# A change to a kernel

A Trainium2 kernel in raw Bass for eight cores. Each change is traced through the code before it is run; then its result is given, and at the end why.

## The inputs

From the reference program:

~~~python
kernel_name = 'mk_recurrent_d1_jaxref_r4_e6d03b'
_drawn_inputs = setup_inputs
def setup_inputs(seed: int=0):
    np.random.seed(seed)
    _w = jnp.asarray
    def _L0_attn_setup():
        import jax, jax.numpy as jnp
        import numpy as np
        B, S, D = (8, 512, 256)
        key = jax.random.key(seed)
        k1, k2, k3, k4 = jax.random.split(key, 4)
        x = jax.random.normal(k1, (B, S, D), dtype=jnp.float32)
        W0 = jax.random.normal(k2, (D, D), dtype=jnp.float32) / jnp.sqrt(jnp.float32(D))
        Wkv = jax.random.normal(k3, (2 * D, D), dtype=jnp.float32) / jnp.sqrt(jnp.float32(D))
        bkv = jax.random.normal(k4, (2 * D,), dtype=jnp.float32) * 0.01
        eta = jnp.float32(0.1)
        return {'x': x, 'W0': W0, 'Wkv': Wkv, 'bkv': bkv, 'eta': eta}
    _L0_attn_in = _L0_attn_setup()
    def _L0_ffn_setup():
        import jax, jax.numpy as jnp
        import numpy as np
        HIDDEN = 256
        NUM_EXPERTS = 16
        TOP_K = 6
        EPS = 1e-10
        key = jax.random.key(seed)
        k1, k2, k3, k4 = jax.random.split(key, 4)
        tokens = jax.random.normal(k1, (4, 512, HIDDEN), dtype=jnp.float32)
        bound = 1.0 / np.sqrt(HIDDEN)
        router_w = jax.random.uniform(k2, (NUM_EXPERTS, HIDDEN), jnp.float32, -bound, bound)
        router_b = jax.random.uniform(k3, (NUM_EXPERTS,), jnp.float32, -bound, bound)
        expert_w = jax.random.normal(k4, (NUM_EXPERTS, HIDDEN, HIDDEN), dtype=jnp.float32) / np.sqrt(HIDDEN)
        return {'tokens': tokens, 'router_w': router_w, 'router_b': router_b, 'expert_w': expert_w}
    _L0_ffn_in = _L0_ffn_setup()
    _d = {'L0_attn_x': _L0_attn_in['x'], 'L0_attn_W0': _L0_attn_in['W0'], 'L0_attn_Wkv': _L0_attn_in['Wkv'], 'L0_attn_bkv': _L0_attn_in['bkv'], 'L0_attn_eta': _L0_attn_in['eta'], 'L0_ffn_router_w': _L0_ffn_in['router_w'], 'L0_ffn_router_b': _L0_ffn_in['router_b'], 'L0_ffn_expert_w': _L0_ffn_in['expert_w']}
    _x0 = _d['L0_attn_x']
    _d['L0_attn_x'] = jax.random.normal(jax.random.fold_in(jax.random.key(seed), 1), (8, 1024, 256), dtype=_x0.dtype)
    del _x0
    return _d
def setup_inputs(seed=0):
    import zlib
    import numpy as np
    out = dict(_drawn_inputs(seed))
    spreads = {}
    factors = {'L0_attn_bkv': 200.0}
    for name, (base, spread) in spreads.items():
        noise = np.random.default_rng([zlib.crc32(name.encode()), seed]).standard_normal(out[name].shape)
        drawn = base * np.exp(spread * noise) if base else spread * noise
        out[name] = jnp.asarray(drawn.astype(out[name].dtype))
    for name, factor in factors.items():
        out[name] = (out[name] * factor).astype(out[name].dtype)
    return out
~~~

## The kernel

This version passes the check below. Parts that the changes do not touch are left out, as marked.

~~~python
import concourse.bass as bass
from concourse import mybir
from contextlib import ExitStack
FP32 = mybir.dt.float32
FP16 = mybir.dt.float16
INT32 = mybir.dt.int32
ALU = mybir.AluOpType
ACT = mybir.ActivationFunctionType
AX = mybir.AxisListType
P = 128
CORES = 8
BATCH, STEPS, D = 8, 1024, 256
COLS = D // CORES
CHUNKS = STEPS * BATCH // P
CHUNK_STEPS = P // BATCH
HALVES = D // P
EXPERTS, TOP_K = 16, 6
VR = COLS + EXPERTS
LN_EPS, EPS = 1e-5, 1e-10
X_SCALE = 256.0
W_TOP = 16384.0
EXPONENT = 0x7F800000
MAGIC = 0x5F3759DF
LOWEST = -3.4028234663852886e38
GROUP = 4
PAIRS = 48
GROUP_SPANS = [(n, n + GROUP) for n in range(0, PAIRS, GROUP)] + [(n, n + 2) for n in range(PAIRS, CHUNKS, 2)]
GROUPS = len(GROUP_SPANS)
GROUP_OF = [g for g, (a, b) in enumerate(GROUP_SPANS) for _ in range(a, b)]
GROUP_END = [b - 1 for _, b in GROUP_SPANS]
NORM_GROUPS = [(0, 2), (2, 8)] + [(n, n + 8) for n in range(8, CHUNKS, 8)]
NEWTON_STEPS = 3
EARLY_OPS = 3 * NEWTON_STEPS
EARLY_NORMS = 2
NORM_GROUP_OF = [n for n, (a, b) in enumerate(NORM_GROUPS) for _ in range(a, b)]
NORM, TURN, GRAM, SQUARE, PROD4 = 5, 4, 3, 2, 1
EXPERT_ITER = [j + (j < CHUNKS - 1) for j in range(CHUNKS)]
MARKED, CHOSEN, GATES = 1, 2, 3
GATE_ITER = [max(GROUP_END[GROUP_OF[j]] + GATES, j + (GROUP + GATES - 1 if j < PAIRS - GROUP else
                                                      GATES + 2 if j < PAIRS else GATES + 1))
             for j in range(CHUNKS)]
DIRECT = CHUNKS - 2
SUM_ITER = [GATE_ITER[j] + (j < DIRECT) for j in range(CHUNKS)]
SILU_ITER = [SUM_ITER[j] + 1 for j in GROUP_END]
BESIDE = [CHUNKS - 5, CHUNKS - 3]
LAST_ITER = CHUNKS - 1
STATS_ITER = [0 if j < 14 else 1 if j < 16 else j // GROUP * GROUP - 14 + j % GROUP // 2 for j in range(CHUNKS)]
X_RING = 8
Z_RING = 10
S_RING = 6
G_RING = 3
E_BANKS = 2
N2T = P - 16
FULL_M = 72
def program(nc, x_in, state_in, expert_in, bias_in, out):
    ctx = ExitStack()
    with ctx:
        def sb(name, shape, dt=FP32):
            return ctx.enter_context(nc.sbuf_tensor(name, shape, dt))
        def pb(name, shape):
            return ctx.enter_context(nc.psum_tensor(name, shape, FP32))
        def sem(name):
            return ctx.enter_context(nc.semaphore(name))
# ... lines 64 to 80 left out
        power = sb("power", [P, EXPERTS])
        rpower = sb("rpower", [P, EXPERTS])
        w_scale = sb("w_scale", [P, EXPERTS])
        unscale = sb("unscale", [P, EXPERTS])
# ... lines 85 to 118 left out
        rdenom = sb("rdenom", [P, G_RING, GROUP])
        total = sb("total", [P, G_RING, GROUP])
        acc = sb("acc", [P, G_RING, GROUP])
        racc = sb("racc", [P, G_RING, GROUP])
        factor = sb("factor", [P, G_RING, GROUP])
        eps_term = sb("eps_term", [P, CHUNKS])
        gate = sb("gate", [P, CHUNKS, EXPERTS])
        z_raw = sb("z_raw", [P, Z_RING, EXPERTS, COLS])
        prod = sb("prod", [P, 3, EXPERTS, COLS])
        pair = sb("pair", [P, 3, EXPERTS // 2, COLS])
        z_sum = sb("z_sum", [P, CHUNKS, COLS])
        z = sb("z", [P, G_RING, GROUP, COLS])
        y = sb("y", [P, G_RING, GROUP, COLS])
        th = sb("th", [P, G_RING, GROUP, COLS])
        silu2 = sb("silu2", [P, G_RING, GROUP, COLS])
        sg = sb("sg", [P, G_RING, GROUP, COLS])
        result = z_sum
        t_bank = pb("t_bank", [P, HALVES, D])
        gram_bank = pb("gram_bank", [P, 512])
        power_bank = pb("power_bank", [P, 512])
# ... lines 139 to 204 left out
        err_done = sem("err_done")
        err_ready = sem("err_ready")
        grad_done = sem("grad_done")
        state_ready = sem("state_ready")
        experts_done = sem("experts_done")
        experts_ready = sem("experts_ready")
        gated = sem("gated")
        gated_beside = sem("gated_beside")
        paired = sem("paired")
        summed = sem("summed")
        marked = sem("marked")
        shifted_l = sem("shifted_l")
        ex_ready = sem("ex_ready")
        replaced = sem("replaced")
        route = [sem(f"route{n}") for n in range(G_RING)]
        sel_scaled = sem("sel_scaled")
        gate_ready = sem("gate_ready")
        eps_ready = sem("eps_ready")
        z_ready = sem("z_ready")
        last_z_ready = sem("last_z_ready")
        y_ready = sem("y_ready")
        th_ready = sem("th_ready")
        silu_ready = sem("silu_ready")
        sg_ready = sem("sg_ready")
        out_ready = sem("out_ready")
        state = state_vr[:, :, 0:COLS]
        resid, value = rvl[:, :, 0:COLS], rvl[:, :, COLS:2 * COLS]
        logit, marked_logit = rvl[:, :, 2 * COLS:COLS + VR], rvl[:, :, 2 * COLS:]
        ROUTE, GUESS, NEWTON = 9, 5, 4 * NEWTON_STEPS
        def of(g):
            return slice(*GROUP_SPANS[g])
        def size(g):
            return GROUP_SPANS[g][1] - GROUP_SPANS[g][0]
        def end(g):
            return GROUP_SPANS[g][1]
        def chunk(j):
            return 0 <= j < CHUNKS
        G56, G58, G60, G62 = range(GROUPS - 4, GROUPS)
        def gated_by_vector(j):
            return j + 1 - sum(n <= j for n in BESIDE)
        def experts_at(k):
            return [j for j in range(CHUNKS) if EXPERT_ITER[j] == k]
        def group_after(k, lag):
            return [g for g in range(GROUPS) if GROUP_END[g] + lag == k]
        block = ctx.enter_context(nc.Block())
        @block.sync
        def _(sp):
            for n, (a, b) in enumerate(x_parts):
                if n == 1:
                    sp.wait_ge(small_loaded, 32)
                if n == 2:
                    sp.wait_ge(w_loaded, 16)
                sp.dma_start(x_all[:, a:b, :], x_in[:, a:b, :]).then_inc(x_loaded[n], 16)
            for g in range(GROUPS):
                sp.wait_ge(out_ready, g + 1)
                sp.dma_start(out[:, of(g), :], result[:, of(g), :]).then_inc(stored, 16)
            sp.wait_ge(stored, 16 * GROUPS)
        @block.gpsimd
        def _(pool):
            nc.gpsimd.memset(ident[:], 0.0).then_inc(pool_blank, 1)
            nc.gpsimd.memset(masks[:], 1.0).then_inc(pool_blank, 1)
            pool.wait_ge(pool_blank, 2)
            nc.gpsimd.affine_select(out=ident[:], in_=ident[:], compare_op=ALU.not_equal, fill=1.0, base=0,
                                    pattern=[[-1, P]], channel_multiplier=1).then_inc(ident_ready, 1)
# ... lines 269 to 276 left out
            for t in (m2, m4, prod8):
                nc.gpsimd.memset(t[:], 0.0).then_inc(zeros_ready, 1)
            nc.gpsimd.memset(ones[:], 1.0).then_inc(zeros_ready, 1)
            nc.gpsimd.memset(rvl[:, :, COLS + VR:], LOWEST).then_inc(zeros_ready, 1)
            def scaled_weights(h):
                pool.wait_ge(scale_step, 7)
                wide = w_scale[:].unsqueeze(2).broadcast_to([P, EXPERTS, COLS])
                nc.gpsimd.tensor_tensor(w_sq[:, h], w_raw[:, h], wide, ALU.mult).then_inc(w_scaled, 1)
            def low_weights(h):
                pool.wait_ge(w_scaled, h + 1)
                pool.wait_ge(w_high, h + 1)
                nc.gpsimd.tensor_tensor(w_lo[:, h], w_sq[:, h], w_hi[:, h], ALU.subtract).then_inc(w_low, 1)
            def newton_step(n, i):
                c, base = slice(*NORM_GROUPS[n]), NEWTON * (n - EARLY_NORMS) + 4 * i
                up = X_SCALE if i == NEWTON_STEPS - 1 else 1.0
                if i == 0:
                    pool.wait_ge(guess_step, GUESS * (n + 1))
                else:
                    pool.wait_ge(newton, base)
                nc.gpsimd.tensor_tensor(squared[:, i, c], root[i][:, c], root[i][:, c], ALU.mult).then_inc(newton, 1)
                pool.wait_ge(newton, base + 1)
                nc.gpsimd.tensor_tensor(scaled[:, i, c], squared[:, i, c], neg_half_v[:, c],
                                        ALU.mult).then_inc(newton, 1)
                pool.wait_ge(newton, base + 2)
                nc.gpsimd.tensor_scalar(correct[:, i, c], scaled[:, i, c], up, 1.5 * up, ALU.mult,
                                        ALU.add).then_inc(newton, 1)
                pool.wait_ge(newton, base + 3)
                nc.gpsimd.tensor_tensor(root[i + 1][:, c], root[i][:, c], correct[:, i, c],
                                        ALU.mult).then_inc(newton, 1)
                if i == NEWTON_STEPS - 1:
                    pool.wait_ge(newton, base + 4)
                    nc.gpsimd.tensor_tensor(shift[:, c], neg_mean[:, c], rstd[:, c], ALU.mult).then_inc(shift_ready, 1)
            def low_part(j):
                pool.wait_ge(xt_ready, 2 * (j + 1))
                r = j % X_RING
                nc.gpsimd.tensor_tensor(xt_lo[:, r].rearrange("p h t -> p (h t)"), xt[:, r].rearrange("p h t -> p (h t)"),
                                        xt_hi[:, r].rearrange("p h t -> p (h t)"), ALU.subtract).then_inc(lo_ready, 1)
            def first_factor(j):
                pool.wait_ge(m1_ready, j + 1)
                if j >= S_RING:
                    pool.wait_ge(err_done, j - S_RING + 1)
                nc.gpsimd.affine_select(out=s0[:, j % S_RING, :], in_=m1[:, j % 2, 1, :], compare_op=ALU.not_equal,
                                        fill=1.0, base=0, pattern=[[-1, P]],
                                        channel_multiplier=1).then_inc(first_ready, 1)
            def gate_beside(j):
                pool.wait_ge(experts_ready, j + 1)
                pool.wait_ge(gate_ready, GROUP_OF[j] + 1)
                pool.wait_ge(paired, j - 2)
                nc.gpsimd.tensor_tensor(prod[:, j % 3], z_raw[:, j % Z_RING],
                                        gate[:, j, :].unsqueeze(2).broadcast_to([P, EXPERTS, COLS]),
                                        ALU.mult).then_inc(gated_beside, 1)
            def pairs(j):
                if j in BESIDE:
                    pool.wait_ge(gated_beside, BESIDE.index(j) + 1)
                else:
                    pool.wait_ge(gated, gated_by_vector(j))
                if j >= 3:
                    pool.wait_ge(summed, j - 2)
                half = EXPERTS // 2
                nc.gpsimd.tensor_tensor(pair[:, j % 3].rearrange("p e c -> p (e c)"),
                                        prod[:, j % 3, 0:half].rearrange("p e c -> p (e c)"),
                                        prod[:, j % 3, half:].rearrange("p e c -> p (e c)"),
                                        ALU.add).then_inc(paired, 1)
            def shift_logits(g):
                pool.wait_ge(top_ready, end(g))
                if g >= G_RING:
                    pool.wait_ge(ex_ready, g - G_RING + 1)
                nc.gpsimd.tensor_tensor(shift_l[:, g % G_RING, 0:size(g)], logit[:, of(g), :],
                                        top[:, of(g), 0:1].broadcast_to([P, size(g), EXPERTS]),
                                        ALU.subtract).then_inc(shifted_l, 1)
            def unscaled_choice(g):
                pool.wait_ge(route[g % G_RING], ROUTE * (g // G_RING) + 1)
                if g >= G_RING:
                    pool.wait_ge(gate_ready, g - G_RING + 1)
                nc.gpsimd.tensor_tensor(sel_u[:, g % G_RING, 0:size(g)], sel[:, g % G_RING, 0:size(g)],
                                        unscale[:].unsqueeze(1).broadcast_to([P, size(g), EXPERTS]),
                                        ALU.mult).then_inc(sel_scaled, 1)
            def before_silu(g):
                pool.wait_ge(summed, end(g))
                pool.wait_ge(eps_ready, g + 1)
                if g >= G_RING:
                    pool.wait_ge(silu_ready, g - G_RING + 1)
                nc.gpsimd.tensor_tensor(z[:, g % G_RING, 0:size(g)], z_sum[:, of(g), :],
                                        eps_term[:, of(g)].unsqueeze(2).broadcast_to([P, size(g), COLS]),
                                        ALU.add).then_inc(z_ready, 1)
            def readout(g):
                pool.wait_ge(err_ready, end(g))
                if g >= G_RING:
                    pool.wait_ge(sg_ready, g - G_RING + 1)
                nc.gpsimd.tensor_tensor(y[:, g % G_RING, 0:size(g)], err[:, of(g), :], value[:, of(g), :],
                                        ALU.add).then_inc(y_ready, 1)
            def output(g):
                pool.wait_ge(sg_ready, g + 1)
                nc.gpsimd.tensor_tensor(result[:, of(g), :], sg[:, g % G_RING, 0:size(g)], x_all[:, of(g), 0:COLS],
                                        ALU.add).then_inc(out_ready, 1)
            low_part(0)
            low_part(1)
            first_factor(0)
            scaled_weights(0)
            first_factor(1)
            scaled_weights(1)
# ... lines 378 to 383 left out
            for k in range(1, LAST_ITER):
                for g in group_after(k, MARKED):
                    shift_logits(g)
                if chunk(k + SQUARE):
                    first_factor(k + SQUARE)
                for g in group_after(k, CHOSEN):
                    unscaled_choice(g)
                for j in range(DIRECT):
                    if GATE_ITER[j] == k:
                        pairs(j)
                if chunk(k + TURN):
                    low_part(k + TURN)
                for g in range(GROUPS):
                    if SILU_ITER[g] == k:
                        before_silu(g)
                        readout(g)
                for g in range(GROUPS):
                    if SILU_ITER[g] + 1 == k:
                        output(g)
                for n in range(EARLY_NORMS, len(NORM_GROUPS)):
                    for i in range(NEWTON_STEPS):
                        if STATS_ITER[NORM_GROUPS[n][1] - 1] + (i if n > EARLY_NORMS else 1) == k:
                            newton_step(n, i)
            gate_beside(CHUNKS - 5)
            unscaled_choice(G60)
            shift_logits(G62)
            pairs(CHUNKS - 5)
            before_silu(G56)
            readout(G56)
            unscaled_choice(G62)
            pairs(CHUNKS - 4)
            gate_beside(CHUNKS - 3)
            before_silu(G58)
            readout(G58)
            pairs(CHUNKS - 3)
            output(G56)
            readout(G60)
            readout(G62)
            before_silu(G60)
            output(G58)
            output(G60)
            output(G62)
        @block.scalar
        def _(act):
            act.dma_start(bias_eta[:], bias_in.broadcast_to([P, VR + 1])).then_inc(small_loaded, 16)
            act.dma_start(state_raw[:], state_in).then_inc(small_loaded, 16)
            act.dma_start(w_raw[:], expert_in).then_inc(w_loaded, 16)
            def weight_squares():
                act.wait_ge(w_loaded, 16)
                nc.scalar.activation(w_sq[:].rearrange("p h e c -> p (h e c)"),
                                     w_raw[:].rearrange("p h e c -> p (h e c)"), ACT.Square).then_inc(w_squared, 1)
            def normalize(j):
                act.wait_ge(shift_ready, NORM_GROUP_OF[j] + 1)
                if NORM_GROUP_OF[j] < EARLY_NORMS:
                    act.wait_ge(early_rstd, NORM_GROUP_OF[j] + 1)
                if j >= X_RING:
                    act.wait_ge(grad_done, j - X_RING + 1)
                nc.scalar.activation(xs[:, j % X_RING, :], x_all[:, j, :], ACT.Identity, bias=shift[:, j:j + 1],
                                     scale=rstd[:, j:j + 1]).then_inc(xn_ready, 1)
            def experts_out(j):
                act.wait_ge(experts_done, j + 1)
                if j >= Z_RING:
                    act.wait_ge(gated, j - Z_RING + 1)
                nc.scalar.activation(z_raw[:, j % Z_RING], e_bank[j % E_BANKS][:], ACT.Copy).then_inc(experts_ready, 1)
            def turned_out(j):
                act.wait_ge(turned, j + 1)
                r = j % X_RING
                if j >= X_RING:
                    act.wait_ge(experts_done, j - X_RING + 1)
                    act.wait_ge(mem_done, j - X_RING + 1)
                nc.scalar.activation(xt_hi[:, r], t_ps, ACT.Copy).then_inc(xt_ready, 1)
                nc.scalar.activation(xt[:, r], t_ps, ACT.Copy).then_inc(xt_ready, 1)
            def squares_out(j):
                act.wait_ge(sq_done, j + 1)
                if j >= 2:
                    act.wait_ge(p4_done, j - 1)
                nc.scalar.activation(m2[0:sq_w, j % 2, P:P + sq_w], n2_ps, ACT.Copy).then_inc(n2_ready, 1)
            def turned_squares_out(j):
                act.wait_ge(sq_turned, j + 1)
                nc.scalar.activation(m2[:, j % 2, 0:sq_w], m2_ps, ACT.Copy).then_inc(m2_ready, 1)
            def fourths_out(j):
                act.wait_ge(p4_done, j + 1)
                if j >= 2:
                    act.wait_ge(prod12_done, j - 1)
                nc.scalar.activation(m4[:, j % 2, 0:p4_w], p4_ps, ACT.Copy).then_inc(m4_ready, 1)
            def product4_out(j):
                act.wait_ge(prod4_done, j + 1)
                if j >= 2:
                    act.wait_ge(prod8_done, j - 1)
                nc.scalar.activation(prod4[0:96, j % 2, :], prod4_ps[0:96, 32:96], ACT.Copy).then_inc(prod4_kept, 1)
            def eighths_out(j):
                act.wait_ge(prod8_done, j + 1)
                if j >= 2:
                    act.wait_ge(prod12_done, j - 1)
                nc.scalar.activation(prod8[0:64, j % 2, :], prod8_ps[:, 32:64], ACT.Copy).then_inc(eighths_ready, 1)
            def error_out(j):
                act.wait_ge(err_done, j + 1)
                nc.scalar.activation(err[:, j, :], err_ps, ACT.Copy).then_inc(err_ready, 1)
            def exponent(g):
                act.wait_ge(shifted_l, g + 1)
                if g >= G_RING:
                    act.wait_ge(route[g % G_RING], ROUTE * (g // G_RING - 1) + 3)
                nc.scalar.activation(ex[:, g % G_RING, 0:size(g)], shift_l[:, g % G_RING, 0:size(g)], ACT.Exp).then_inc(ex_ready, 1)
            def tanh(g):
                if g < G62:
                    act.wait_ge(z_ready, g + 1)
                else:
                    act.wait_ge(last_z_ready, 1)
                if g >= G_RING:
                    act.wait_ge(silu_ready, g - G_RING + 1)
                nc.scalar.activation(th[:, g % G_RING, 0:size(g)], z[:, g % G_RING, 0:size(g)], ACT.Tanh, scale=0.5).then_inc(th_ready, 1)
            weight_squares()
            normalize(0)
            normalize(1)
            turned_out(0)
            turned_out(1)
            act.wait_ge(zeros_ready, 5)
            squares_out(0)
            turned_squares_out(0)
            fourths_out(0)
# ... lines 504 to 553 left out
        def _(dve):
            steps = [0]
            def link(ins):
                steps[0] += 1
                ins.then_inc(setup_step, 1)
                dve.wait_ge(setup_step, steps[0])
            def scaled_masks():
                dve.wait_ge(small_loaded, 32)
                link(nc.vector.tensor_scalar(neg_g[:], bias_eta[:, VR:], -2.0 / (BATCH * D * X_SCALE * X_SCALE), None,
                                             ALU.mult))
                dve.wait_ge(masks_ready, 2)
                nc.vector.tensor_scalar(masks[:], masks[:], neg_g[:], None, ALU.mult).then_inc(masks_scaled, 1)
            def first_state():
                w0, w_value = state_raw[:, :, 0:COLS], state_raw[:, :, COLS:2 * COLS]
                nc.vector.tensor_scalar(state_vr[:, :, COLS:], state_raw[:, :, COLS:], 1.0 / X_SCALE, None,
                                        ALU.mult).then_inc(vr_ready, 1)
                link(nc.vector.tensor_tensor(w0, w0, w_value, ALU.subtract))
                nc.vector.tensor_scalar(state, w0, 1.0 / X_SCALE, None, ALU.mult).then_inc(state_ready, 1)
                nc.vector.tensor_scalar(signed_bias[:, 0:COLS], bias_eta[:, 0:COLS], -1.0, None,
                                        ALU.mult).then_inc(bias_ready, 1)
                nc.vector.tensor_copy(signed_bias[:, COLS:], bias_eta[:, 0:VR]).then_inc(bias_ready, 1)
            def newton_op(n, m):
# ... lines 576 to 585 left out
                else:
                    ins = nc.vector.scalar_tensor_tensor(out=to[:, c], in0=scaled[:, i, c], scalar=1.5,
                                                         in1=root[i][:, c], op0=ALU.add, op1=ALU.mult)
                ins.then_inc(early_newton, 1)
            def scaled_deviations(n):
                c = slice(*NORM_GROUPS[n])
                dve.wait_ge(early_newton, EARLY_OPS * (n + 1))
                nc.vector.tensor_scalar(rstd[:, c], unscaled_rstd[:, c], X_SCALE, None, ALU.mult).then_inc(early_rstd, 1)
                nc.vector.scalar_tensor_tensor(out=shift[:, c], in0=neg_mean[:, c], scalar=X_SCALE,
                                               in1=unscaled_rstd[:, c], op0=ALU.mult,
                                               op1=ALU.mult).then_inc(shift_ready, 1)
            def weight_norms():
                dve.wait_ge(w_squared, 1)
                nc.vector.tensor_reduce(sq_part[:], w_sq[:].rearrange("p h e c -> p e h c"), AX.XY,
                                        ALU.add).then_inc(sq_ready, 1)
            def scale_op(m):
                if m == 0:
                    dve.wait_ge(norm_done, 1)
                else:
                    dve.wait_ge(scale_step, min(m, 5))
                if m == 0:
                    ins = nc.vector.tensor_scalar(clamped[:], norm_ps, 2.0 ** -40, None, ALU.max)
                elif m == 1:
                    ins = nc.vector.tensor_scalar(halved[:], clamped[:].bitcast(INT32), 1, None,
                                                  ALU.logical_shift_right)
                elif m == 2:
                    ins = nc.vector.tensor_scalar(shifted[:], halved[:], float(129 << 22), None, ALU.add)
                elif m == 3:
                    ins = nc.vector.tensor_scalar(power[:].bitcast(INT32), shifted[:], EXPONENT, None, ALU.bitwise_and)
                elif m == 4:
                    ins = nc.vector.reciprocal(rpower[:], power[:])
                elif m == 5:
                    ins = nc.vector.tensor_scalar(w_scale[:], rpower[:], W_TOP, None, ALU.mult)
                else:
                    ins = nc.vector.tensor_scalar(unscale[:], power[:], 1.0 / (W_TOP * X_SCALE), None, ALU.mult)
                ins.then_inc(scale_step, 1)
            def high_weights(h):
                dve.wait_ge(scale_step, 7)
                wide = w_scale[:].unsqueeze(2).broadcast_to([P, EXPERTS, COLS])
                nc.vector.tensor_tensor(w_hi[:, h], w_raw[:, h], wide, ALU.mult).then_inc(w_high, 1)
            def statistics(j):
                dve.wait_ge(x_loaded[[a <= j < b for a, b in x_parts].index(True)], 16)
                if j >= 8:
                    dve.wait_ge(mv_ready, j - 7)
                nc.vector.bn_stats(stats[:, j % 8, :], x_all[:, j, :]).then_inc(stats_ready, 1)
            def mean_and_variance(j):
                dve.wait_ge(stats_ready, j + 1)
                nc.vector.bn_aggr(mv[:, j, :], stats[:, j % 8, :]).then_inc(mv_ready, 1)
            def guesses(n):
                c, base = slice(*NORM_GROUPS[n]), GUESS * n
                dve.wait_ge(mv_ready, NORM_GROUPS[n][1])
                nc.vector.tensor_scalar(vare[:, c], mv[:, c, 1], LN_EPS, None, ALU.add).then_inc(guess_step, 1)
                nc.vector.tensor_scalar(neg_half_v[:, c], mv[:, c, 1], LN_EPS, -0.5, ALU.add,
                                        ALU.mult).then_inc(guess_step, 1)
                nc.vector.tensor_scalar(neg_mean[:, c], mv[:, c, 0], -1.0, None, ALU.mult).then_inc(guess_step, 1)
                dve.wait_ge(guess_step, base + 1)
                nc.vector.tensor_scalar(half_bits[:, c], vare[:, c].bitcast(INT32), 1, None,
                                        ALU.logical_shift_right).then_inc(guess_step, 1)
                dve.wait_ge(guess_step, base + 4)
                nc.vector.tensor_scalar(root[0][:, c].bitcast(INT32), half_bits[:, c], -1.0, float(MAGIC), ALU.mult,
                                        ALU.add).then_inc(guess_step, 1)
            def masked_gram(j):
                dve.wait_ge(gram_done, j + 1)
                if j == 0:
                    dve.wait_ge(masks_scaled, 1)
                if j >= 2:
                    dve.wait_ge(sq_done, j - 1)
                    dve.wait_ge(first_ready, j - 1)
                nc.vector.tensor_tensor(m1[:, j % 2], gram_ps.unsqueeze(1).broadcast_to([P, 2, P]), masks[:],
                                        ALU.mult).then_inc(m1_ready, 1)
            def top_logits(j):
                dve.wait_ge(resid_ready, j + 1)
                nc.vector.max(top[:, j, :], logit[:, j, :]).then_inc(top_ready, 1)
            def second_factor(j):
                dve.wait_ge(p4_done, j + 1)
                r = j % S_RING
                nc.vector.tensor_tensor(s0[0:112, r, 16:P], s0[0:112, r, 16:P], p4s_ps[0:112, :],
                                        ALU.add).then_inc(s2_ready, 1)
            def third_factor(j):
                dve.wait_ge(prod4_kept, j + 1)
                r = j % S_RING
                nc.vector.tensor_tensor(s0[0:96, r, 32:P], s0[0:96, r, 32:P], prod4_ps[0:96, :],
                                        ALU.add).then_inc(s4_ready, 1)
            def fourth_factor(j):
                dve.wait_ge(prod12_done, j + 1)
                r = j % S_RING
                nc.vector.tensor_tensor(s0[0:64, r, 64:P], s0[0:64, r, 64:P], prod8_ps,
                                        ALU.add).then_inc(s0_ready, 1)
            def residual(j):
                dve.wait_ge(mem_done, j + 1)
                if j == 0:
                    dve.wait_ge(bias_ready, 2)
                nc.vector.tensor_tensor(rvl[:, j, 0:COLS + VR], mem_ps, signed_bias[:], ALU.add).then_inc(resid_ready, 1)
            def update(j):
                dve.wait_ge(grad_done, j + 1)
                dve.wait_ge(state_ready, j + 1)
                nc.vector.scalar_tensor_tensor(out=state, in0=grad_ps.rearrange("p (h c) -> p h c", h=HALVES),
                                               scalar=neg_g[:], in1=state, op0=ALU.mult,
                                               op1=ALU.add).then_inc(state_ready, 1)
            def gate_experts(j):
                dve.wait_ge(experts_ready, j + 1)
                dve.wait_ge(gate_ready, GROUP_OF[j] + 1)
                if 3 <= j < DIRECT + 3:
                    dve.wait_ge(paired, j - 2)
                if j >= DIRECT + 3:
                    dve.wait_ge(summed, j - 2)
                nc.vector.tensor_tensor(prod[:, j % 3], z_raw[:, j % Z_RING],
                                        gate[:, j, :].unsqueeze(2).broadcast_to([P, EXPERTS, COLS]),
                                        ALU.mult).then_inc(gated, 1)
            def sum_experts(j):
                if j < DIRECT:
                    dve.wait_ge(paired, j + 1)
                    terms = pair[:, j % 3]
                else:
                    dve.wait_ge(gated, gated_by_vector(j))
                    terms = prod[:, j % 3]
                nc.vector.tensor_reduce(z_sum[:, j, :], terms.rearrange("p e c -> p c e"), AX.X,
                                        ALU.add).then_inc(summed, 1)
            def mark(g):
                dve.wait_ge(top_ready, end(g))
                nc.vector.memset(top[:, of(g), TOP_K:8], LOWEST).then_inc(marked, 1)
            def replace(j):
                g = GROUP_OF[j]
                dve.wait_ge(marked, g + 1)
                if g >= G_RING:
                    dve.wait_ge(route[g % G_RING], ROUTE * (g // G_RING - 1) + 1)
                nc.vector.match_replace(rest[:, g % G_RING, j - GROUP_SPANS[g][0], :], top[:, j, :], marked_logit[:, j, :],
                                        LOWEST).then_inc(replaced, 1)
            def choose(g):
                r, n = g % G_RING, size(g)
                dve.wait_ge(replaced, end(g))
                dve.wait_ge(ex_ready, g + 1)
                if g >= G_RING:
                    dve.wait_ge(sel_scaled, g - G_RING + 1)
                nc.vector.scalar_tensor_tensor(out=sel[:, r, 0:n], in0=rest[:, r, 0:n, 0:EXPERTS], scalar=LOWEST,
                                               in1=ex[:, r, 0:n], op0=ALU.is_equal, op1=ALU.mult).then_inc(route[g % G_RING], 1)
            def both_sums(g):
                r, n = g % G_RING, size(g)
                dve.wait_ge(route[g % G_RING], ROUTE * (g // G_RING) + 1)
                nc.vector.tensor_reduce(sel_sum[:, r, 0:n], sel[:, r, 0:n], AX.X, ALU.add).then_inc(route[g % G_RING], 1)
                nc.vector.tensor_reduce(ex_sum[:, r, 0:n], ex[:, r, 0:n], AX.X, ALU.add).then_inc(route[g % G_RING], 1)
            def denominator(g):
                r, n = g % G_RING, size(g)
                dve.wait_ge(route[g % G_RING], ROUTE * (g // G_RING) + 3)
                nc.vector.scalar_tensor_tensor(out=denom[:, r, 0:n], in0=ex_sum[:, r, 0:n], scalar=EPS,
                                               in1=sel_sum[:, r, 0:n], op0=ALU.mult, op1=ALU.add).then_inc(route[g % G_RING], 1)
            def one_over_denominator(g):
                r, n = g % G_RING, size(g)
                dve.wait_ge(route[g % G_RING], ROUTE * (g // G_RING) + 4)
                nc.vector.reciprocal(rdenom[:, r, 0:n], denom[:, r, 0:n]).then_inc(route[g % G_RING], 1)
            def weights_total(g):
                r, n = g % G_RING, size(g)
                dve.wait_ge(route[g % G_RING], ROUTE * (g // G_RING) + 5)
                nc.vector.tensor_tensor(total[:, r, 0:n], sel_sum[:, r, 0:n], rdenom[:, r, 0:n],
                                        ALU.mult).then_inc(route[g % G_RING], 1)
            def guarded_total(g):
                r, n = g % G_RING, size(g)
                dve.wait_ge(route[g % G_RING], ROUTE * (g // G_RING) + 6)
                nc.vector.tensor_scalar(acc[:, r, 0:n], total[:, r, 0:n], EPS, None, ALU.max).then_inc(route[g % G_RING], 1)
                nc.vector.tensor_scalar(eps_term[:, of(g)], total[:, r, 0:n], EPS, None,
                                        ALU.mult).then_inc(eps_ready, 1)
            def one_over_total(g):
                r, n = g % G_RING, size(g)
                dve.wait_ge(route[g % G_RING], ROUTE * (g // G_RING) + 7)
                nc.vector.reciprocal(racc[:, r, 0:n], acc[:, r, 0:n]).then_inc(route[g % G_RING], 1)
            def gate_factor(g):
                r, n = g % G_RING, size(g)
                dve.wait_ge(route[g % G_RING], ROUTE * (g // G_RING) + 8)
                nc.vector.tensor_tensor(factor[:, r, 0:n], rdenom[:, r, 0:n], racc[:, r, 0:n],
                                        ALU.mult).then_inc(route[g % G_RING], 1)
            def gates(g):
                r, n = g % G_RING, size(g)
                dve.wait_ge(route[g % G_RING], ROUTE * (g // G_RING) + 9)
                dve.wait_ge(sel_scaled, g + 1)
                nc.vector.tensor_tensor(gate[:, of(g), :], sel_u[:, r, 0:n],
                                        factor[:, r, 0:n].unsqueeze(2).broadcast_to([P, n, EXPERTS]),
                                        ALU.mult).then_inc(gate_ready, 1)
            def silu(g):
                r, n = g % G_RING, size(g)
                dve.wait_ge(th_ready, g + 1)
                if g >= G_RING:
                    dve.wait_ge(sg_ready, g - G_RING + 1)
                nc.vector.scalar_tensor_tensor(out=silu2[:, r, 0:n], in0=th[:, r, 0:n], scalar=1.0, in1=z[:, r, 0:n],
                                               op0=ALU.add, op1=ALU.mult).then_inc(silu_ready, 1)
            def sum_before_silu(g):
                dve.wait_ge(summed, end(g))
                dve.wait_ge(eps_ready, g + 1)
                dve.wait_ge(silu_ready, g - G_RING + 1)
                nc.vector.tensor_tensor(z[:, g % G_RING, 0:size(g)], z_sum[:, of(g), :],
                                        eps_term[:, of(g)].unsqueeze(2).broadcast_to([P, size(g), COLS]),
                                        ALU.add).then_inc(last_z_ready, 1)
            def product(g):
                r, n = g % G_RING, size(g)
                dve.wait_ge(silu_ready, g + 1)
                dve.wait_ge(y_ready, g + 1)
                if g >= G_RING:
                    dve.wait_ge(out_ready, g - G_RING + 1)
                nc.vector.scalar_tensor_tensor(out=sg[:, r, 0:n], in0=silu2[:, r, 0:n], scalar=0.5, in1=y[:, r, 0:n],
                                               op0=ALU.mult, op1=ALU.mult).then_inc(sg_ready, 1)
            statistics(0)
            statistics(1)
            mean_and_variance(0)
            mean_and_variance(1)
            guesses(0)
            for m in range(EARLY_OPS):
                newton_op(0, m)
            scaled_deviations(0)
            scaled_masks()
# ... lines 794 to 830 left out
            for k in range(1, LAST_ITER):
# ... lines 832 to 844 left out
                for j in range(CHUNKS):
                    if GATE_ITER[j] == k:
                        gate_experts(j)
                if chunk(k + PROD4):
                    third_factor(k + PROD4)
                for g in finished:
                    silu(g)
                for g in routed:
                    both_sums(g)
                top_logits(k)
                for g in routed:
                    denominator(g)
                for j in fresh:
                    statistics(j)
                for g in routed:
                    one_over_denominator(g)
                for g in finished:
                    product(g)
                for j in fresh:
                    mean_and_variance(j)
                for g in routed:
                    weights_total(g)
                for j in fresh:
                    if j + 1 == NORM_GROUPS[NORM_GROUP_OF[j]][1]:
                        guesses(NORM_GROUP_OF[j])
                for g in routed:
                    guarded_total(g)
# ... lines 872 to 890 left out
            fourth_factor(CHUNKS - 1)
            denominator(G60)
            residual(CHUNKS - 1)
            one_over_denominator(G60)
            weights_total(G60)
            top_logits(CHUNKS - 1)
            guarded_total(G60)
            mark(G62)
            one_over_total(G60)
            replace(CHUNKS - 2)
            replace(CHUNKS - 1)
            gate_factor(G60)
            choose(G62)
            gates(G60)
            both_sums(G62)
            gate_experts(CHUNKS - 4)
            denominator(G62)
            sum_experts(CHUNKS - 5)
            one_over_denominator(G62)
            silu(G56)
            weights_total(G62)
            product(G56)
            guarded_total(G62)
            sum_experts(CHUNKS - 4)
            one_over_total(G62)
            gate_factor(G62)
            gates(G62)
            gate_experts(CHUNKS - 2)
            silu(G58)
            gate_experts(CHUNKS - 1)
            product(G58)
            sum_experts(CHUNKS - 3)
            sum_experts(CHUNKS - 2)
            sum_experts(CHUNKS - 1)
            sum_before_silu(G62)
            silu(G60)
            product(G60)
            silu(G62)
            product(G62)
        @block.tensor
        def _(pe):
            def transposes(j):
                pe.wait_ge(xn_ready, j + 1)
                if j >= 1:
                    pe.wait_ge(xt_ready, 2 * j)
                for h in range(HALVES):
                    last = nc.tensor.transpose(t_bank[:, h, 0:P], xs[:, j % X_RING, h * P:(h + 1) * P], ident[:])
                last.then_inc(turned, 1)
            def keep_warm(n):
                for _ in range(n):
                    nc.tensor.matmul(e_bank[0][:, 0:4, :], ident[:], ident[:], start=True, stop=True)
            def norms():
                pe.wait_ge(zeros_ready, 5)
                pe.wait_ge(sq_ready, 1)
                nc.tensor.matmul(norm_ps, ones[:], sq_part[:], start=True, stop=True).then_inc(norm_done, 1)
# ... lines 946 to 957 left out
            def squares(j):
                pe.wait_ge(m1_ready, j + 1)
                if j >= 1:
                    pe.wait_ge(m4_ready, j)
                m, mt = m1[:, j % 2, 0, :], m1[:, j % 2, 1, :]
                nc.tensor.matmul(n2_ps, m[:, 0:sq_w], mt[:, 16:P], start=True, stop=True).then_inc(sq_done, 1)
            def turned_squares(j):
                pe.wait_ge(n2_ready, j + 1)
                nc.tensor.transpose(m2_ps, m2[0:sq_w, j % 2, N2T:N2T + P], ident[0:sq_w, 0:sq_w]).then_inc(sq_turned, 1)
            def fourths(j):
                pe.wait_ge(m2_ready, j + 1)
                pe.wait_ge(first_ready, j + 1)
                if j >= 1:
                    pe.wait_ge(s4_ready, j)
                sq, sqt = m2[:, j % 2, 0:P], m2[:, j % 2, N2T:N2T + P]
                nc.tensor.matmul(p4_ps, sqt, sq[:, 0:p4_w], start=True, stop=True)
                nc.tensor.matmul(p4s_ps[0:112, :], sq[:, 0:112], s0[:, j % S_RING, 16:P], start=True,
                                 stop=True).then_inc(p4_done, 1)
            def product4(j):
                pe.wait_ge(m4_ready, j + 1)
                pe.wait_ge(s2_ready, j + 1)
                nc.tensor.matmul(prod4_ps[0:96, :], m4[:, j % 2, 0:96], s0[:, j % S_RING, 32:P], start=True,
                                 stop=True).then_inc(prod4_done, 1)
            def product8(j):
                pe.wait_ge(prod4_kept, j + 1)
                if j >= 1:
                    pe.wait_ge(s0_ready, j)
                nc.tensor.matmul(eighth_ps, m4[0:96, j % 2, 0:FULL_M], prod4[0:96, j % 2, :], start=True,
                                 stop=True).then_inc(prod8_done, 1)
            def product12(j):
                pe.wait_ge(eighths_ready, j + 1)
                nc.tensor.matmul(prod12_ps, m4[0:96, j % 2, 0:FULL_M], prod8[0:96, j % 2, :], start=False, stop=True,
                                 skip_group_check=True).then_inc(prod12_done, 1)
            def memory(j):
                pe.wait_ge(state_ready, j + 1)
                if j == 0:
                    pe.wait_ge(vr_ready, 1)
                for h in range(HALVES):
                    last = nc.tensor.matmul(mem_ps, xt[:, j % X_RING, h, :], state_vr[:, h, :], start=(h == 0),
                                            stop=(h == HALVES - 1))
                last.then_inc(mem_done, 1)
            def errors(j):
                pe.wait_ge(s0_ready, j + 1)
                pe.wait_ge(resid_ready, j + 1)
                nc.tensor.matmul(err_ps, s0[:, j % S_RING, :], resid[:, j, :], start=True,
                                 stop=True).then_inc(err_done, 1)
            def gradient(j):
                pe.wait_ge(err_ready, j + 1)
                for h in range(HALVES):
                    last = nc.tensor.matmul(grad_ps[:, h * COLS:(h + 1) * COLS],
                                            xs[:, j % X_RING, h * P:(h + 1) * P], err[:, j, :], start=True, stop=True)
                last.then_inc(grad_done, 1)
            def experts(j, part):
# ... lines 1011 to 1020 left out
                if part == 5:
                    ins.then_inc(experts_done, 1)
            pe.wait_ge(ident_ready, 1)
            keep_warm(12)
# ... lines 1025 to 1089 left out
def kernel(L0_attn_x, L0_attn_W0, L0_attn_Wkv, L0_attn_bkv, L0_attn_eta, L0_ffn_router_w, L0_ffn_router_b,
# ... lines 1091 to 1094 left out
    def turned(a, core, axis):
        a = np.asarray(a)
        head, tail = np.split(a, [core * COLS], axis=axis)
        return np.concatenate([tail, head], axis=axis)
    def halves(w):
        return np.ascontiguousarray(w.reshape(HALVES, P, -1).transpose(1, 0, 2))
# ... lines 1101 to 1117 left out
    args = [nc.dram_tensor(n, a.shape, mybir.dt.from_np(a.dtype), kind="ExternalInput").ap()
            for n, a in in_maps[0].items()]
    out = nc.dram_tensor("out_rows", (P, CHUNKS, COLS), FP32, kind="ExternalOutput").ap()
# ... lines 1121 to 1125 left out
~~~

## The check

Each version is built for the chip and then run in the instruction-level simulator with its race detector on. The run must end, and the outputs must be finite and agree with the reference within bounds. A version can fail by a data race, a semaphore race, a deadlock, NaN or inf, wrong values, a read of memory that it has not written, or a refusal by the build. The simulator fills memory that was never written with NaN and refuses most reads of bytes that still belong to an earlier tile. The race detector takes semaphore waits and drains, with what follows from them, as order. Queue order serves between TensorE's matmuls and transposes, except in the row-tile case below; on another engine it does not order a compute instruction's write after an earlier compute instruction's read, whatever the distance. It also counts as data races, when nothing orders them, two engines on one PSUM bank and 32-partition quadrant, reads included; two matmuls from different row tiles of one tiling mode into one bank and quadrant; and two Pool instructions in which different Q7 cores both read or both write the same 16 partitions, the cores being counted from each operand's start partition. A wait on an engine's compute instruction covers its earlier compute instructions. Most reads of SBUF or PSUM bytes last written under another tensor's name are refused, padding included.

## Change 1, to the kernel above

~~~diff
--- before.py
+++ after.py
@@ -40,6 +40,7 @@
                                                       GATES + 2 if j < PAIRS else GATES + 1))
              for j in range(CHUNKS)]
 DIRECT = CHUNKS - 2
+QUARTERED = CHUNKS - 6
 SUM_ITER = [GATE_ITER[j] + (j < DIRECT) for j in range(CHUNKS)]
 SILU_ITER = [SUM_ITER[j] + 1 for j in GROUP_END]
 BESIDE = [CHUNKS - 5, CHUNKS - 3]
@@ -126,6 +127,7 @@
         z_raw = sb("z_raw", [P, Z_RING, EXPERTS, COLS])
         prod = sb("prod", [P, 3, EXPERTS, COLS])
         pair = sb("pair", [P, 3, EXPERTS // 2, COLS])
+        quad = sb("quad", [P, 3, EXPERTS // 4, COLS])
         z_sum = sb("z_sum", [P, CHUNKS, COLS])
         z = sb("z", [P, G_RING, GROUP, COLS])
         y = sb("y", [P, G_RING, GROUP, COLS])
@@ -211,6 +213,7 @@
         gated = sem("gated")
         gated_beside = sem("gated_beside")
         paired = sem("paired")
+        quartered = sem("quartered")
         summed = sem("summed")
         marked = sem("marked")
         shifted_l = sem("shifted_l")
@@ -330,13 +333,24 @@
                     pool.wait_ge(gated_beside, BESIDE.index(j) + 1)
                 else:
                     pool.wait_ge(gated, gated_by_vector(j))
-                if j >= 3:
+                if 3 <= j < QUARTERED + 3:
+                    pool.wait_ge(quartered, j - 2)
+                if j >= QUARTERED + 3:
                     pool.wait_ge(summed, j - 2)
                 half = EXPERTS // 2
                 nc.gpsimd.tensor_tensor(pair[:, j % 3].rearrange("p e c -> p (e c)"),
                                         prod[:, j % 3, 0:half].rearrange("p e c -> p (e c)"),
                                         prod[:, j % 3, half:].rearrange("p e c -> p (e c)"),
                                         ALU.add).then_inc(paired, 1)
+            def quarters(j):
+                pool.wait_ge(paired, j + 1)
+                if j >= 3:
+                    pool.wait_ge(summed, j - 2)
+                fourth = EXPERTS // 4
+                nc.gpsimd.tensor_tensor(quad[:, j % 3].rearrange("p e c -> p (e c)"),
+                                        pair[:, j % 3, 0:fourth].rearrange("p e c -> p (e c)"),
+                                        pair[:, j % 3, fourth:].rearrange("p e c -> p (e c)"),
+                                        ALU.add).then_inc(quartered, 1)
             def shift_logits(g):
                 pool.wait_ge(top_ready, end(g))
                 if g >= G_RING:
@@ -365,6 +379,13 @@
                     pool.wait_ge(sg_ready, g - G_RING + 1)
                 nc.gpsimd.tensor_tensor(y[:, g % G_RING, 0:size(g)], err[:, of(g), :], value[:, of(g), :],
                                         ALU.add).then_inc(y_ready, 1)
+            def product(g):
+                r, n = g % G_RING, size(g)
+                pool.wait_ge(silu_ready, g + 1)
+                pool.wait_ge(y_ready, g + 1)
+                if g >= G_RING:
+                    pool.wait_ge(out_ready, g - G_RING + 1)
+                nc.gpsimd.tensor_tensor(sg[:, r, 0:n], silu2[:, r, 0:n], y[:, r, 0:n], ALU.mult).then_inc(sg_ready, 1)
             def output(g):
                 pool.wait_ge(sg_ready, g + 1)
                 nc.gpsimd.tensor_tensor(result[:, of(g), :], sg[:, g % G_RING, 0:size(g)], x_all[:, of(g), 0:COLS],
@@ -393,12 +414,17 @@
                         pairs(j)
                 if chunk(k + TURN):
                     low_part(k + TURN)
+                for j in range(QUARTERED):
+                    if GATE_ITER[j] == k:
+                        quarters(j)
                 for g in range(GROUPS):
                     if SILU_ITER[g] == k:
                         before_silu(g)
                         readout(g)
                 for g in range(GROUPS):
                     if SILU_ITER[g] + 1 == k:
+                        product(g)
+                    if SILU_ITER[g] + 2 == k:
                         output(g)
                 for n in range(EARLY_NORMS, len(NORM_GROUPS)):
                     for i in range(NEWTON_STEPS):
@@ -416,12 +442,16 @@
             before_silu(G58)
             readout(G58)
             pairs(CHUNKS - 3)
+            product(G56)
             output(G56)
             readout(G60)
             readout(G62)
             before_silu(G60)
+            product(G58)
             output(G58)
+            product(G60)
             output(G60)
+            product(G62)
             output(G62)
         @block.scalar
         def _(act):
@@ -491,7 +521,7 @@
                     act.wait_ge(last_z_ready, 1)
                 if g >= G_RING:
                     act.wait_ge(silu_ready, g - G_RING + 1)
-                nc.scalar.activation(th[:, g % G_RING, 0:size(g)], z[:, g % G_RING, 0:size(g)], ACT.Tanh, scale=0.5).then_inc(th_ready, 1)
+                nc.scalar.activation(th[:, g % G_RING, 0:size(g)], z[:, g % G_RING, 0:size(g)], ACT.Tanh).then_inc(th_ready, 1)
             weight_squares()
             normalize(0)
             normalize(1)
@@ -617,7 +647,7 @@
                 elif m == 5:
                     ins = nc.vector.tensor_scalar(w_scale[:], rpower[:], W_TOP, None, ALU.mult)
                 else:
-                    ins = nc.vector.tensor_scalar(unscale[:], power[:], 1.0 / (W_TOP * X_SCALE), None, ALU.mult)
+                    ins = nc.vector.tensor_scalar(unscale[:], power[:], 0.5 / (W_TOP * X_SCALE), None, ALU.mult)
                 ins.then_inc(scale_step, 1)
             def high_weights(h):
                 dve.wait_ge(scale_step, 7)
@@ -693,7 +723,10 @@
                                         gate[:, j, :].unsqueeze(2).broadcast_to([P, EXPERTS, COLS]),
                                         ALU.mult).then_inc(gated, 1)
             def sum_experts(j):
-                if j < DIRECT:
+                if j < QUARTERED:
+                    dve.wait_ge(quartered, j + 1)
+                    terms = quad[:, j % 3]
+                elif j < DIRECT:
                     dve.wait_ge(paired, j + 1)
                     terms = pair[:, j % 3]
                 else:
@@ -742,7 +775,7 @@
                 r, n = g % G_RING, size(g)
                 dve.wait_ge(route[g % G_RING], ROUTE * (g // G_RING) + 6)
                 nc.vector.tensor_scalar(acc[:, r, 0:n], total[:, r, 0:n], EPS, None, ALU.max).then_inc(route[g % G_RING], 1)
-                nc.vector.tensor_scalar(eps_term[:, of(g)], total[:, r, 0:n], EPS, None,
+                nc.vector.tensor_scalar(eps_term[:, of(g)], total[:, r, 0:n], 0.5 * EPS, None,
                                         ALU.mult).then_inc(eps_ready, 1)
             def one_over_total(g):
                 r, n = g % G_RING, size(g)
@@ -774,14 +807,6 @@
                 nc.vector.tensor_tensor(z[:, g % G_RING, 0:size(g)], z_sum[:, of(g), :],
                                         eps_term[:, of(g)].unsqueeze(2).broadcast_to([P, size(g), COLS]),
                                         ALU.add).then_inc(last_z_ready, 1)
-            def product(g):
-                r, n = g % G_RING, size(g)
-                dve.wait_ge(silu_ready, g + 1)
-                dve.wait_ge(y_ready, g + 1)
-                if g >= G_RING:
-                    dve.wait_ge(out_ready, g - G_RING + 1)
-                nc.vector.scalar_tensor_tensor(out=sg[:, r, 0:n], in0=silu2[:, r, 0:n], scalar=0.5, in1=y[:, r, 0:n],
-                                               op0=ALU.mult, op1=ALU.mult).then_inc(sg_ready, 1)
             statistics(0)
             statistics(1)
             mean_and_variance(0)
@@ -858,8 +883,6 @@
                     statistics(j)
                 for g in routed:
                     one_over_denominator(g)
-                for g in finished:
-                    product(g)
                 for j in fresh:
                     mean_and_variance(j)
                 for g in routed:
@@ -909,7 +932,6 @@
             one_over_denominator(G62)
             silu(G56)
             weights_total(G62)
-            product(G56)
             guarded_total(G62)
             sum_experts(CHUNKS - 4)
             one_over_total(G62)
@@ -918,15 +940,12 @@
             gate_experts(CHUNKS - 2)
             silu(G58)
             gate_experts(CHUNKS - 1)
-            product(G58)
             sum_experts(CHUNKS - 3)
             sum_experts(CHUNKS - 2)
             sum_experts(CHUNKS - 1)
             sum_before_silu(G62)
             silu(G60)
-            product(G60)
             silu(G62)
-            product(G62)
         @block.tensor
         def _(pe):
             def transposes(j):
~~~

### Trace

1. The diff in order:
 - Constant `QUARTERED = CHUNKS - 6` = 58.
 - Buffer `quad` [P, 3, 4, 32] and semaphore `quartered`.
 - `pairs` waits on `quartered` or `summed`; new Pool `quarters` writes `quad`.
 - New Pool `product` writes `sg`, increments `sg_ready`.
 - Pool loop: `quarters` after `low_part`; `product` at `SILU_ITER[g] + 1`; `output` moved to `SILU_ITER[g] + 2`.
 - Pool tail: four `product` calls added.
 - `tanh` loses `scale=0.5`; `unscale` and `eps_term` are halved.
 - `sum_experts` reads `quad` for j < 58.
 - Vector loses `product`, its loop calls and four tail calls.

2. Constants. CHUNKS = 1024*8/128 = 64, LAST_ITER = 63, so `range(1, LAST_ITER)` runs k = 1..62. Groups: 12 spans of 4 for n = 0..44, then 8 spans of 2 for 48..62, so GROUPS = 20. G56, G58, G60, G62 are 16, 17, 18, 19. Group 15 is (54, 56), group end 55.

3. Do the halved scales still give the same function? `unscale` halves `sel_u`, hence `gate`, hence `z_sum`. `eps_term` is halved too, so both `before_silu` and `sum_before_silu` form z/2. `tanh` then takes tanh(z/2) with no scale, and `silu2 = (th + 1) * z/2` is silu(z). The new `product` drops the 0.5. `acc` still uses EPS on the unhalved `total`. The factors agree exactly.

4. Shapes and legality of `quarters`. `pair` has 8 expert rows and fourth = 4, so `pair[:, r, 0:4]` and `pair[:, r, 4:]` each hold 128 fp32, as does `quad[:, r]`. All are SBUF, which Pool may use. Each operand starts at partition 0, so each Q7 core works on its own 16 partitions. Growth is 3*4*32*4 = 1536 bytes per partition; the full SBUF total cannot be formed from the printed declarations.

5. Ring safety of `pair` and `quad`. `quarters(0)` waits `paired` >= 1 and writes slot 0; `sum_experts(0)` waits `quartered` >= 1. `quarters(3)` waits `summed` >= 1, i.e. the read of slot 0. `pairs(3)` waits `quartered` >= 1, the read of `pair` slot 0. At the boundary `pairs(60)` waits `quartered` >= 58, `quarters(57)`, the last one. `pairs(61)` waits `summed` >= 59, the Vector read of `pair` by `sum_experts(58)`. `prod` reuse still waits on `paired`, whose instruction is still the reader of `prod`. Every reuse has its wait.

6. Can `quarters` be left unissued or stall? `GATE_ITER[57]` = max(57+3, 57+4) = 61, so all 58 fall in the loop. At k = 50, j = 44 and 45 meet: `pairs(44)`, `pairs(45)`, then both `quarters`. `pairs(45)` needs `quartered` >= 43, and `quarters(42)` has `GATE_ITER` 48, earlier. `quarters(45)` needs `summed` >= 43, and `sum_experts(42)` has `SUM_ITER` 49. No cycle is visible.

7. Does moving `product` leave a buffer unprotected? It waits `silu_ready` for `silu2`, `y_ready` for `y`, and `out_ready` g-2 before overwriting the `sg` slot. `silu` still waits `sg_ready` before rewriting `silu2`, and that increment now comes from Pool's read of it. `readout` waits `sg_ready` for `y`. `before_silu` waits `silu_ready` for `z`. `output(g)` waits `sg_ready` g+1, an explicit wait. Each of these semaphores keeps a single incrementing engine. The places close.

8. Is every `product` and `output` issued? The first trip: group 0 ends at j = 3, `GATE_ITER[3]` = max(6, 9) = 9, `SUM_ITER` = 10, `SILU_ITER` = 11; `product(0)` at k = 12, `output(0)` at k = 13. A middle one: group 11 ends at j = 47, `GATE_ITER` = max(50, 52) = 52, `SILU_ITER` = 54, output at 56. Both exist.

9. The last groups of the loop. Group 14 ends at j = 53: `GATE_ITER` = max(56, 57) = 57, `SUM_ITER` 58, `SILU_ITER` 59, product at 60, output at 61. Group 15 ends at j = 55: `GATE_ITER` = max(58, 59) = 59, `SUM_ITER` 60, `SILU_ITER` 61, product at 62. Its output falls due at k = 63, beyond the last trip 62. Under the old `SILU_ITER[g] + 1 == k` it fell at 62.

10. Does the tail supply `output(15)`? The Pool tail lists `output(G56)`, `output(G58)`, `output(G60)`, `output(G62)`, which are 16 to 19. The tail is printed whole, and the lines left out of the Pool stream stand before the loop. So `output(15)` is issued nowhere and `out_ready` receives 15 + 4 = 19 increments.

11. Who waits for the missing one? Pool `product(G60)` needs `out_ready` >= 16: after 0..14 and G56 it stands at 16. `product(G62)` needs 17: G58 makes 17. So Pool finishes. On sync, `sp.wait_ge(out_ready, g + 1)` for g = 19 demands 20; the count stops at 19. Sync never passes, nor does it reach `stored` >= 320.

12. Could a race precede it? With the count one short, the store of group 15 starts at out_ready 16, after `output(G56)`, and reads `z_sum` rows 54 and 55. Those were last written by `sum_experts`, already waited for by Pool's `before_silu(15)`, whose completion leads through `z_ready`, `tanh`, `silu` and `product(15)`. Group 16's store waits for 17, after `output(G58)`; group 18's store waits for 19, `output(G62)`. No later write touches the rows being stored, so these stores are stale or late but ordered.

13. Weighing. The arithmetic, rings and operand legality hold on the printed lines. The missing `output(15)` is certain on every schedule: row group 54..55 would be unfinished, but the run would stop before any comparison because sync waits for a twentieth increment that no instruction makes. The forecast is a hang.

Verdict before the run: it deadlocks (chance of passing: 2 in 100).

### Result

The version deadlocked.

~~~text
DeadlockException: Deadlock detected!
simulate(): machine quiescent with 5 timeline(s) still parked — deadlock:
  Core 0: SP is stuck at I-102 (DMACopy, kernel.py:263): out_ready (Sem185) is 19 and must be >= 20. Everything found on this core that adds to it has run; PL I-1473 (TensorTensor, kernel.py:391) is the last in program order.
  Core 0: ACT is stuck at I-8982 (EventSemaphore, just after kernel.py:524): barrier_Pool_Activation_PE_DVE_SP_release (Sem97) is 0 and must be >= 1. PL I-8991 (EventSemaphore) would add 4, but comes 1 instruction after I-8990, where PL is stuck.
  Core 0: PE is stuck at I-8984 (EventSemaphore, just after kernel.py:1039): barrier_Pool_Activation_PE_DVE_SP_release (Sem97) is 0 and must be >= 1. PL I-8991 (EventSemaphore) would add 4, but comes 1 instruction after I-8990, where PL is stuck.
  Core 0: PL is stuck at I-8990 (EventSemaphore, just after kernel.py:391): barrier_Pool_Activation_PE_DVE_SP_gather (Sem96) is 3 and must be >= 4. SP I-8987 (Drain, just after kernel.py:263) would add 1, but comes 2 instructions after I-102, where SP is stuck.
  Core 0: DVE is stuck at I-8986 (EventSemaphore, just after kernel.py:801): barrier_Pool_Activation_PE_DVE_SP_release (Sem97) is 0 and must be >= 1. PL I-8991 (EventSemaphore) would add 4, but comes 1 instruction after I-8990, where PL is stuck.
~~~

## Trying a fix

Steps 9 to 11 found this fault: `output(15)` falls due at k = 63, beyond the loop, and the tail omits it. The message agrees: SP's I-102 needs `out_ready` 20, has 19, and PL I-1473 is its last adder. The repair supplies that call before `output(G56)`.

~~~diff
--- before.py
+++ after.py
@@ -431,4 +431,5 @@
                         if STATS_ITER[NORM_GROUPS[n][1] - 1] + (i if n > EARLY_NORMS else 1) == k:
                             newton_step(n, i)
+            output(G56 - 1)
             gate_beside(CHUNKS - 5)
             unscaled_choice(G60)
~~~

Group 15's `product` is issued at k = 62, so the added call's `sg_ready` >= 16 can be met. `out_ready` gets its sixteenth count in group order and ends at 20. Every group from 0 to 19 then has one `product` and one `output`. The wait also covers Pool's earlier read of `z_sum` in `before_silu(15)`. No space is added. The remaining risk is wrong values or a race that the hang hid in lines left out; the other four engines had reached the final barrier. Chance of passing: 94 in 100.

The patched version passed the check.

The run confirms that the one added call ends the deadlock and that no race or wrong value was hidden behind it; it does not show how a chip behaves, since the patched version was not run on one. The patch cures the fault and gives up no part of the change. The call could also stand in trip 62, after `product(15)`, in place of the head of the tail.

## Why change 1 failed

The rule that decides is that a wait above every increment ever made is never met; it comes from the code and the message. Before the change, the test `SILU_ITER[g] + 1 == k` kept the loop's last `output` inside the last trip, so the tail needed only the last four groups. The Trainium skill's hang-debugging page names unsatisfiable semaphore waits as a cause of hangs, so a chip would hang too (not run).

The trace in hindsight. The forecast was right. Steps 9, 10 and 11 decided it, and they hold. The message confirms step 11's claim that Pool finishes its own work: it stands in the closing barrier. That also settles step 6's doubt about a cycle through `quarters`; the step took the `sum_experts` trips from `SUM_ITER`, while the Vector loop lines that call it are left out. The deadlock report names no race, in line with step 12. The patched version passes with the same `quad` ring, halved scales and Pool `product`, which supports steps 3 to 7.

To carry over. When a change moves a call to a later trip of a bounded loop, compute the trip for the last items the loop handles and check that the code after the loop picks up each one that falls past the end. Then count the increments against the largest wait.
